# A change to a kernel

A Trainium2 kernel in Tile for eight cores. Each change is traced through the code before it is run; then its result is given, and at the end why.

## The inputs

From the reference program:

~~~python
kernel_name = 'mk_macaron_d1_jaxref_r8_19df3a'
~~~

The reference program's inputs, by name, type and shape, before any split over the cores:

~~~text
L0_attn_x: bfloat16 [2, 1024, 256]
L0_attn_Wq: bfloat16 [256, 256]
L0_attn_Wk: bfloat16 [256, 256]
L0_attn_Wv: bfloat16 [256, 256]
L0_attn_Wo: bfloat16 [256, 256]
L0_attn_Wg1: bfloat16 [256, 16]
L0_attn_Wg2: bfloat16 [16, 256]
L0_attn_norm_weight: bfloat16 [256]
L0_ffn_gate_weight: bfloat16 [32, 256]
L0_ffn_w1: bfloat16 [32, 128, 256]
L0_ffn_w2: bfloat16 [32, 256, 128]
L0_ffn_w3: bfloat16 [32, 128, 256]
L0_ffn_sw1: bfloat16 [256, 256]
L0_ffn_sw2: bfloat16 [256, 256]
L0_ffn_sw3: bfloat16 [256, 256]
~~~

## The kernel

This version passes the check below.

~~~python
import numpy as np
import ml_dtypes
import concourse.bass as bass
import concourse.tile as tile
from concourse import mybir
F32 = mybir.dt.float32
I32 = mybir.dt.int32
BF16 = mybir.dt.bfloat16
F16 = mybir.dt.float16
ALU = mybir.AluOpType
ACTF = mybir.ActivationFunctionType
AX = mybir.AxisListType
P = 128
NH, HD = 16, 16
H = 256
E, I = 32, 128
MAGIC = float(0x5F3759DF)
def input_shard_spec():
    return {"L0_attn_x": (None, ("core_a", "core_b", "hbm"), None)}
def _head(j, half, par):
    return half * 8 + 2 * j + par
def _tables():
    slopes = 2.0 ** (-8.0 * (np.arange(NH) + 1.0) / NH)
    bf = ml_dtypes.bfloat16
    r = np.arange(P)
    d = r % HD
    s = np.arange(P)
    theta = 10000.0 ** (-2.0 * (d % 8) / HD)
    rot = np.zeros((8, P, 2, P), np.float64)
    for c in range(8):
        pos = c * P + np.arange(P)
        ang = (pos[None, :].astype(np.float32) * theta[:, None].astype(np.float32)).astype(np.float64)
        rot[c, :, 0] = np.cos(ang)
        rot[c, :, 1] = np.sin(ang) * np.where(d < 8, -1.0, 1.0)[:, None]
    diff = s[None, :] - s[:, None]
    D = np.zeros((P, 16, P), np.float64)
    for j in range(4):
        for half in range(2):
            for par in range(2):
                h = _head(j, half, par)
                D[:, j * 4 + half * 2 + par] = np.where(diff >= 0, np.exp(-slopes[h] * np.maximum(diff, 0)), 0.0)
    cb = np.zeros((P, 128 + 128 + 256 + 16), np.float64)
    cb[:, 0:128] = np.eye(P)
    cb[:, 128:256] = (r[:, None] // HD) == (r[None, :] // HD)
    for half in range(2):
        sl = slopes[half * 8 + r // HD]
        cb[:, 256 + half * 128 : 384 + half * 128] = np.exp(-sl[:, None] * (s[None, :] + 1.0))
    cb[:, 512:528] = np.exp(-slopes[None, :] * (127.0 - s[:, None]))
    cf = np.zeros((8, P, 18), np.float64)
    for c in range(8):
        for half in range(2):
            sl = slopes[half * 8 + r // HD]
            for slot in range(c):
                cf[c, :, slot * 2 + half] = np.exp(-sl * 128.0 * (c - 1 - slot))
            cf[c, :, 16 + half] = (r % 32 < 16) if half == 0 else (r % 32 >= 16)
    return rot.astype(np.float16), D.astype(np.float16), cb.astype(bf), cf.astype(np.float32)
ARRIVE = {
    "x": 11.1, "cb": 11.7, "gw": 12.6, "ffn_sw1": 13.2, "ffn_sw3": 14.5, "ffn_sw2": 14.9, "rot": 12.8, "cf": 14.1,
    "act": 11.0, "lib": 15.9,
    "w1T0": 12.6, "w3T0": 14.1, "w2T0": 15.8, "w1T1": 17.7, "w3T1": 19.8, "w2T1": 21.9, "w1T2": 24.0, "w3T2": 26.0,
    "w2T2": 28.1, "w1T3": 30.2, "w3T3": 32.3, "w2T3": 34.3, "w1T4": 34.8, "w3T4": 36.0, "w2T4": 37.2, "wk": 37.6,
    "wq": 38.0, "wv": 38.4, "wo": 38.8, "wg1": 39.0, "wg2": 39.3, "nw": 39.7,
    "Dt": 41.5,
}
CHUNK_OF = {e: c for c, (a, b) in enumerate([(0, 4), (4, 12), (12, 20), (20, 28), (28, 32)]) for e in range(a, b)}
EXCH = 0.4
HOLD = 5.0
TOL = 1
SEED = 995337
EVAC = (4, 6, 8)
JIT = 0.5
class Plan:
    LAT = {"V": 0.13, "S": 0.17, "T": 0.2, "G": 0.2, "D": 0.0}
    def __init__(self, engines, tags, start):
        self.engines, self.tags, self.start = engines, tags, start
        self.kind, self.tiles, self.last_w, self.readers = {}, {}, {}, {}
        self.ops, self.ext, self.touch = [], {}, {}
    def buf(self, key, make, tag=None):
        self.kind[key] = (make, tag)
        return key
    def __getitem__(self, key):
        if key not in self.tiles:
            self.tiles[key] = self.kind[key][0]()
        return self.tiles[key]
    def op(self, eng, cost, fn, r=(), w=(), post=0.0, bonus=0.0):
        n = len(self.ops)
        preds = {}
        for k in r:
            if k in self.last_w:
                preds[self.last_w[k]] = True
        for k in w:
            if k in self.last_w:
                preds.setdefault(self.last_w[k], False)
            for q in self.readers.get(k, ()):
                preds.setdefault(q, False)
        preds.pop(n, None)
        for k in r:
            self.readers.setdefault(k, []).append(n)
        for k in w:
            self.last_w[k] = n
            self.readers[k] = []
        new = [k for k in w if k in self.kind and k not in self.touch]
        for k in {*r, *w}:
            self.touch.setdefault(k, []).append(n)
        ready = max([self.ext[k] for k in r if k in self.ext], default=0.0)
        self.ops.append(dict(eng=eng, cost=cost, fn=fn, preds=preds, post=post, bonus=bonus, new=new, ext=ready, w=[*w]))
    def lat(self, p, q, raw):
        a, b = self.ops[p]["eng"], self.ops[q]["eng"]
        if a == b and (a == "T" or not raw):
            return 0.0
        return self.LAT[a] + (self.ops[p]["post"] if raw else 0.0)
    def run(self):
        ops, n = self.ops, len(self.ops)
        succ = [[] for _ in ops]
        for q, o in enumerate(ops):
            for p, raw in o["preds"].items():
                succ[p].append((q, raw))
        pl = [0.0] * n
        for p in range(n - 1, -1, -1):
            pl[p] = ops[p]["cost"] + max([pl[q] + self.lat(p, q, raw) for q, raw in succ[p]], default=ops[p]["post"])
        jit = np.random.RandomState(SEED).uniform(0.0, JIT, n)
        prio = [pl[k] + ops[k]["bonus"] + jit[k] for k in range(n)]
        left = [len(o["preds"]) for o in ops]
        ready = [o["ext"] for o in ops]
        end = [None] * n
        free = dict.fromkeys("VSTGD", self.start)
        live = {t: [] for t in self.tags}
        cand = {e: {k for k in range(n) if not left[k] and ops[k]["eng"] == e} for e in free}
        order = []
        high = [k for k in range(n) if ops[k]["bonus"] >= HOLD]
        asap = [0.0] * n
        def look():
            for k in high:
                if end[k] is None:
                    t = ops[k]["ext"]
                    for p, raw in ops[k]["preds"].items():
                        e = end[p] if end[p] is not None else asap[p] + ops[p]["cost"]
                        t = max(t, e + self.lat(p, k, raw))
                    asap[k] = t
        def slot_time(k):
            t = 0.0
            need = {}
            for key in ops[k]["new"]:
                tag = self.kind[key][1]
                if tag is None:
                    continue
                need[tag] = need.get(tag, 0) + 1
                at = len(live[tag]) + need[tag] - 1 - self.tags[tag]
                if at < 0:
                    continue
                users = self.touch[live[tag][at]]
                if any(end[u] is None for u in users):
                    return None
                t = max([t] + [end[u] + (0.0 if ops[u]["eng"] == ops[k]["eng"] else self.LAT[ops[u]["eng"]]) for u in users])
            return t
        while len(order) < n:
            best = late = None
            look()
            for e, ks in cand.items():
                soon = [(asap[q], prio[q]) for q in high if end[q] is None and ops[q]["eng"] == e]
                starts = {}
                for k in ks:
                    s = slot_time(k)
                    if s is not None:
                        starts[k] = max(free[e], ready[k], s)
                if not starts:
                    continue
                held = {
                    k for k in starts
                    if any(p > prio[k] + 4 and starts[k] <= a < starts[k] + ops[k]["cost"] - TOL for a, p in soon)
                }
                if len(held) == len(starts):
                    k = min(starts, key=starts.get)
                    if late is None or starts[k] < late[0]:
                        late = (starts[k], k)
                    continue
                for k in held:
                    del starts[k]
                lo = min(starts.values()) + 0.02
                k = max((k for k in starts if starts[k] <= lo), key=lambda k: (prio[k], -k))
                if best is None or starts[k] < best[0]:
                    best = (starts[k], k)
            best = best or late
            assert best is not None, "the plan is stuck"
            s, k = best
            o = ops[k]
            cand[o["eng"]].discard(k)
            end[k] = free[o["eng"]] = s + o["cost"]
            for key in o["new"]:
                if self.kind[key][1] is not None:
                    live[self.kind[key][1]].append(key)
            for q, raw in succ[k]:
                left[q] -= 1
                ready[q] = max(ready[q], end[k] + self.lat(k, q, raw))
                if not left[q]:
                    cand[ops[q]["eng"]].add(q)
            order.append((s, k))
        self.end = max(end[k] + ops[k]["post"] for k in range(n))
        self.order = order
        for _, k in order:
            ops[k]["fn"]()
class Pinned:
    def __init__(self, tc, engine):
        self._tc, self._engine = tc, engine
    def __getattr__(self, name):
        call = getattr(self._engine, name)
        return lambda *a, **k: self._tc.keep_in_program_order(call(*a, **k))
def kernel(tc, ins, outs):
    nc = tc.nc
    out = outs[0]
    rot_np, D_np, cb_np, cf_np = _tables()
    rot_d = nc.inline_tensor(rot_np, name="rot_tab")
    D_d = nc.inline_tensor(D_np, name="dec_tab")
    cb_d = nc.inline_tensor(cb_np, name="cb_tab")
    cf_d = nc.inline_tensor(cf_np, name="cf_tab")
    i = {k[3:]: v for k, v in ins.items()}
    with (
        tc.sbuf_pool(name="const", bufs=1) as cp,
        tc.sbuf_pool(name="work", bufs=1) as wp,
        tc.sbuf_pool(name="rot", bufs=4) as rp,
        tc.psum_pool(name="ps", bufs=1) as pp,
    ):
        V, S, T, G = (Pinned(tc, e) for e in (nc.vector, nc.scalar, nc.tensor, nc.gpsimd))
        x = cp.tile([P, 2, H], BF16, name="x")
        nc.sync.dma_start(out=x[:], in_=i["attn_x"].rearrange("b p h -> p b h"))
        cb = cp.tile([P, 528], BF16, name="cb")
        warm = cp.tile([P, 2], BF16, name="warm")
        V.memset(warm[:], 0.0)
        S.dma_start(out=cb[:], in_=cb_d[:, :])
        warm3 = cp.tile([P, 2], BF16, name="warm3")
        S.activation(warm3[:], warm[:], ACTF.Silu)
        ident = cb[:, 0:128]
        bmask = cb[:, 128:256]
        decq = cb[:, 256:512].rearrange("p (f t) -> p f t", f=2)
        deck = cb[:, 512:528]
        gw = cp.tile([E, H], BF16, name="gw")
        S.dma_start(out=gw[:], in_=i["ffn_gate_weight"][:, :])
        sw = {}
        for n in ("ffn_sw1", "ffn_sw3", "ffn_sw2"):
            sw[n] = cp.tile([P, 2, 256], BF16, name=n)
            S.dma_start(out=sw[n][:], in_=i[n].rearrange("(c p) n -> p c n", p=P))
        chunks = [(0, 4), (4, 12), (12, 20), (20, 28), (28, 32)]
        w1f = i["ffn_w1"].rearrange("e i h -> (e i) h")
        w3f = i["ffn_w3"].rearrange("e i h -> (e i) h")
        w2f = i["ffn_w2"].rearrange("e h i -> (e h) i")
        w1m, w3m, w2m = {}, {}, {}
        wq = cp.tile([P, 2, H], BF16, name="wq")
        wk = cp.tile([P, 2, H], BF16, name="wk")
        wv = cp.tile([P, 2, H], BF16, name="wv")
        wo = cp.tile([P, 2, H], BF16, name="wo")
        wg1 = cp.tile([P, 2, HD], BF16, name="wg1")
        wg2 = cp.tile([HD, H], BF16, name="wg2")
        nw = cp.tile([P, 2], BF16, name="nw")
        Dt = cp.tile([P, 16, P], F16, name="Dt")
        for ci, (a, b) in enumerate(chunks):
            n = b - a
            t1 = cp.tile([P, 2, n * 128], BF16, name=f"w1T{ci}")
            t3 = cp.tile([P, 2, n * 128], BF16, name=f"w3T{ci}")
            t2 = cp.tile([P, 1, n * 256], BF16, name=f"w2T{ci}")
            nc.sync.dma_start_transpose(out=t1[:], in_=w1f[a * 128 : b * 128, :])
            nc.sync.dma_start_transpose(out=t3[:], in_=w3f[a * 128 : b * 128, :])
            nc.sync.dma_start_transpose(out=t2[:], in_=w2f[a * 256 : b * 256, :])
            for e in range(a, b):
                o_ = e - a
                w1m[e] = [t1[:, c, o_ * 128 : (o_ + 1) * 128] for c in range(2)]
                w3m[e] = [t3[:, c, o_ * 128 : (o_ + 1) * 128] for c in range(2)]
                w2m[e] = t2[:, 0, o_ * 256 : (o_ + 1) * 256]
        for t, nm in ((wk, "attn_Wk"), (wq, "attn_Wq"), (wv, "attn_Wv"), (wo, "attn_Wo"), (wg1, "attn_Wg1")):
            nc.sync.dma_start(out=t[:], in_=i[nm].rearrange("(c p) n -> p c n", p=P))
        nc.sync.dma_start(out=wg2[:], in_=i["attn_Wg2"][:, :])
        with nc.allow_non_contiguous_dma(reason="256 elements"):
            nc.sync.dma_start(out=nw[:], in_=i["attn_norm_weight"].rearrange("(c p) -> p c", p=P))
        nc.sync.dma_start(out=Dt[:], in_=D_d[:, :, :])
        pid = nc.gpsimd.partition_id()
        rot = cp.tile([P, 2, P], F16, name="rot")
        nc.gpsimd.dma_start(out=rot[:], in_=rot_d[bass.ds(pid, 1)].rearrange("o p a t -> p (o a) t"))
        cf = cp.tile([P, 18], F32, name="cf")
        nc.gpsimd.dma_start(out=cf[:], in_=cf_d[bass.ds(pid, 1)].rearrange("o p a -> p (o a)"))
        warm2 = cp.tile([P, 2], BF16, name="warm2")
        nc.gpsimd.partition_broadcast(warm2[:], warm[0:1, :])
        ones = cp.tile([P, P], BF16, name="ones")
        V.memset(ones[:], 1.0)
        twice = cp.tile([P, P], BF16, name="twice")
        ident16 = cp.tile([P, P], F16, name="ident16")
        A, B_, g = "a", "b", "g"
        tags = {"a": 2, "b": 2, "g": 2, "y0": 1, "y1": 1, "sl": 4, "bs": 4, "m0": 2, "m": 14, "h": 6, "qks": 2, "qku": 2, "pt": 4}
        K = Plan("VSTGD", tags, 10.0)
        for key, at in ARRIVE.items():
            K.ext[key] = at
        def ps(key, tag, shape, dt=F32):
            K.buf(key, lambda: pp.tile(shape, dt, name=key, tag=tag, bufs=tags[tag]), tag)
            return key
        def sb(key, shape, dt=F32, tag=None):
            if tag is None:
                K.buf(key, lambda: wp.tile(shape, dt, name=key))
            else:
                K.buf(key, lambda: rp.tile(shape, dt, name=tag, bufs=tags[tag]), tag)
            return key
        def v(cost, fn, r=(), w=(), **k):
            K.op("V", cost, fn, r, w, **k)
        def s(cost, fn, r=(), w=(), **k):
            K.op("S", cost, fn, r, w, **k)
        def t_(cost, fn, r=(), w=(), **k):
            K.op("T", cost, fn, r, w, **k)
        def bcast(ap, n, shape):
            return ap.rearrange("p (h o) -> p h o", o=1).to_broadcast(shape)
        MM, CM = 0.067, 0.1
        def rsqrt(var_key, var, eps, nm, bonus):
            v64, z, tt, ww, rs = (sb(f"{q}{nm}", [P, 1]) for q in ("v64", "z", "tt", "ww", "rs"))
            b = dict(bonus=bonus)
            v(0.07, lambda: V.tensor_scalar(K[v64][:], var(), eps, 64.0 / 9.0, ALU.add, ALU.mult), [var_key], [v64], **b)
            v(0.07, lambda: V.tensor_scalar(K[z][:].bitcast(I32), K[v64][:].bitcast(I32), -0.5, MAGIC, ALU.mult, ALU.add),
              [v64], [z], **b)
            v(0.19, lambda: V.tensor_scalar(K[tt][:], K[z][:], K[z][:], K[v64][:], ALU.mult, ALU.mult), [z, v64], [tt], **b)
            v(0.07, lambda: V.scalar_tensor_tensor(K[ww][:], K[tt][:], -10.0 / 3.0, K[tt][:], ALU.add, ALU.mult), [tt], [ww], **b)
            v(0.07, lambda: V.scalar_tensor_tensor(K[rs][:], K[ww][:], 5.0, K[z][:], ALU.add, ALU.mult), [ww, z], [rs], **b)
            return rs
        def layernorm(src_key, src, nm, bonus, eps=1e-5):
            st, mv = sb(f"st{nm}", [P, 6]), sb(f"mv{nm}", [P, 2])
            xn, xnT = sb(f"xn{nm}", [P, H], F16), sb(f"xnT{nm}", [P, 2, P], F16)
            v(0.335, lambda: V.bn_stats(out=K[st][:], in_=src()), [src_key], [st], bonus=bonus)
            v(0.075, lambda: V.bn_aggr(out=K[mv][:], in_=K[st][:]), [st], [mv], bonus=bonus)
            rs = rsqrt(mv, lambda: K[mv][:, 1:2], eps, nm, bonus)
            v(0.32, lambda: V.tensor_scalar(K[xn][:], src(), K[mv][:, 0:1], K[rs][:], ALU.subtract, ALU.mult),
              [src_key, mv, rs], [xn], bonus=bonus)
            tp = ps(f"tp{nm}", g, [P, 2, P], F16)
            def tr():
                for c in range(2):
                    T.transpose(K[tp][:, c], K[xn][:, c * P : (c + 1) * P], ident16[:])
            t_(2 * MM, tr, [xn, "ident16"], [tp], bonus=bonus)
            s(0.264, lambda: S.copy(out=K[xnT][:], in_=K[tp][:]), [tp], [xnT], bonus=bonus)
            return xnT, mv, rs
        def gating(L_key, L, scale_key, scale, nm, bonus, dma):
            gs, m8, pen, k8 = (sb(f"{q}{nm}", [P, 8]) for q in ("gs", "m8", "pen", "k8"))
            tmp, th, r1, ex, ce = (sb(f"{q}{nm}", [P, E]) for q in ("tmp", "th", "r1", "ex", "ce"))
            nb, Z, ss, den = (sb(f"{q}{nm}", [P, 1]) for q in ("nb", "Z", "ss", "den"))
            ceb = sb(f"ceb{nm}", [P, E], F16)
            b = dict(bonus=bonus)
            g4 = lambda ap: ap.rearrange("p (g k) -> p g k", k=4)
            sk = [scale_key] if scale_key else []
            v(0.1, lambda: V.tensor_reduce(out=K[gs][:], in_=g4(L()), axis=AX.X, op=ALU.max), [L_key], [gs], **b)
            v(0.08, lambda: V.max(out=K[m8][:], in_=K[gs][:]), [gs], [m8], **b)
            if scale_key:
                v(0.13, lambda: V.tensor_scalar(K[nb][:], K[m8][:, 0:1], scale(), -1.0, ALU.mult, ALU.mult), [m8] + sk, [nb], **b)
            else:
                v(0.07, lambda: V.tensor_scalar(K[nb][:], K[m8][:, 0:1], -scale(), None, ALU.mult), [m8], [nb], **b)
            s(0.2, lambda: S.activation(K[th][:], L(), ACTF.Tanh, bias=K[nb][:], scale=scale()), [L_key, nb] + sk, [th], **b)
            v(0.133, lambda: V.tensor_scalar(K[pen][:], K[gs][:], K[m8][:, 2:3], -1e30, ALU.is_lt, ALU.mult), [gs, m8], [pen], **b)
            v(0.1, lambda: V.tensor_tensor(
                g4(K[tmp][:]), g4(L()), K[pen][:].rearrange("p (g o) -> p g o", o=1).to_broadcast([P, 8, 4]), ALU.add),
              [L_key, pen], [tmp], **b)
            v(0.1, lambda: V.max(out=K[k8][:], in_=K[tmp][:]), [tmp], [k8], **b)
            v(0.085, lambda: V.tensor_scalar(K[r1][:], K[th][:], -1.0, 1.0, ALU.mult, ALU.add), [th], [r1], **b)
            v(0.269, lambda: V.reciprocal(out=K[r1][:], in_=K[r1][:]), [r1], [r1], **b)
            v(0.1, lambda: V.scalar_tensor_tensor(K[ex][:], K[th][:], 1.0, K[r1][:], ALU.add, ALU.mult, accum_out=K[Z][:]),
              [th, r1], [ex, Z], **b)
            v(0.163, lambda: V.scalar_tensor_tensor(
                K[ce][:], K[tmp][:], K[k8][:, 5:6], K[ex][:], ALU.is_ge, ALU.mult, accum_out=K[ss][:]),
              [tmp, k8, ex], [ce, ss], **b)
            v(0.07, lambda: V.scalar_tensor_tensor(K[den][:], K[Z][:], 1e-20, K[ss][:], ALU.mult, ALU.add), [Z, ss], [den], **b)
            v(0.075, lambda: V.reciprocal(out=K[den][:], in_=K[den][:]), [den], [den], **b)
            v(0.146, lambda: V.tensor_scalar(K[ceb][:], K[ce][:], K[den][:], None, ALU.mult), [ce, den], [ceb], **b)
            ct, ceT, row = ps(f"ct{nm}", g, [E, P], F16), sb(f"ceT{nm}", [E, P], F16), f"row{nm[0]}"
            if row not in K.kind:
                sb(row, [1, E * P], F16)
            t_(MM, lambda: T.transpose(K[ct][:], K[ceb][:], ident16[:]), [ceb], [ct], **b)
            s(0.158, lambda: S.copy(out=K[ceT][:], in_=K[ct][:]), [ct], [ceT], **b)
            eng = {"G": nc.gpsimd, "D": nc.sync}[dma]
            K.op(dma, 0.6, lambda: eng.dma_start(out=K[row][:].rearrange("p (e t) -> p e t", e=E), in_=K[ceT][:]),
                 [ceT], [row], post=3.4 if dma == "G" else 1.9, **b)
            bc = []
            for q in range(4):
                key = f"bc{nm[0]}{q}"
                if key not in K.kind:
                    K.buf(key, lambda key=key: wp.tile([P, 8, P], F16, name=key))
                bc.append(key)
                def pb(key=key, q=q):
                    pool_last[0] = G.partition_broadcast(
                        K[key][:].rearrange("p e t -> p (e t)"), K[row][:, q * 1024 : (q + 1) * 1024])
                K.op("G", 0.88, pb, [row, "lib"], [key], **b)
            return bc
        pool_last = [None]
        held = []
        def hold():
            if not held:
                held.append(1)
                tc.hold_ready_signals([list(range(8))], pool_last[0].ins)
        def ffn(t, ph, xnT, bc, evac, bonus):
            y = ps(f"y{ph}{t}", f"y{t}", [P, H])
            b_ = dict(bonus=bonus)
            first = ph == "p"
            if first:
                t_(4 * MM, lambda: T.matmul(K[y][:], lhsT=twice[:], rhs=x[:, t], start=True, stop=False), ["x", "twice"], [y], **b_)
            chain = [f"{q}{ph}{t}" for q in ("ups", "muls", "gates")]
            for ui in ([1, 2, 0] if first else [0, 1, 2]) + [3, 4, 5, 6, 7, 8]:
                n = 2 if ui == 0 else 4
                nm = f"{ph}{t}_{ui}"
                a, b = ps(f"a{nm}", "a", [P, 4, P]), ps(f"b{nm}", "b", [P, 4, P])
                ci = 0 if ui == 0 else CHUNK_OF[ui * 4 - 4]
                for dst, wi in ((a, 0), (b, 1)):
                    def mm(dst=dst, wi=wi, ui=ui, n=n, b=b):
                        K[dst], K[b]
                        for k in range(n):
                            for c in range(2):
                                if ui == 0:
                                    lw = K[("ffn_sw1T", "ffn_sw3T")[wi]][:, c, k * P : (k + 1) * P]
                                else:
                                    lw = (w1m, w3m)[wi][ui * 4 - 4 + k][c]
                                T.matmul(K[dst][:, k], lhsT=lw, rhs=K[xnT][:, c], start=(c == 0), stop=(c == 1))
                    wk_ = ("ffn_sw1T", "ffn_sw3T")[wi] if ui == 0 else f"w{(1, 3)[wi]}T{ci}"
                    t_(2 * n * MM, mm, [xnT, wk_, chain[0]], [a, b, chain[0]] if wi == 0 else [b, chain[0]], **b_)
                sl, m = sb(f"sl{nm}", [P, 4, P], F16, "sl"), sb(f"m{nm}", [P, 4, P], BF16, "m" if ui else "m0")
                s(0.478 if n == 4 else 0.264, lambda a=a, sl=sl, n=n: S.activation(K[sl][:, :n], K[a][:, :n], ACTF.Silu),
                  [a], [sl], **b_)
                src, cost = b, 0.602 if n == 4 else 0.335
                if ui and (evac or ui in EVAC):
                    src, cost = sb(f"bs{nm}", [P, 4, P], F16, "bs"), 0.335
                    s(0.478, lambda src=src, b=b: S.copy(out=K[src][:], in_=K[b][:]), [b], [src], **b_)
                v(cost, lambda m=m, src=src, sl=sl, n=n: V.tensor_tensor(K[m][:, :n], K[src][:, :n], K[sl][:, :n], ALU.mult),
                  [src, sl, chain[1]], [m, chain[1]], **b_)
                h = m
                if ui:
                    h = sb(f"h{nm}", [P, 4, P], BF16, "h")
                    e = ui * 4 - 4
                    v(0.335, lambda h=h, m=m, e=e: V.tensor_tensor(
                        K[h][:], K[m][:], K[bc[e // 8]][:, e % 8 : e % 8 + 4], ALU.mult), [m, bc[e // 8], chain[2]], [h, chain[2]], **b_)
                def down(ui=ui, n=n, h=h):
                    for k in range(n):
                        rw = K["ffn_sw2T"][:, k] if ui == 0 else w2m[ui * 4 - 4 + k]
                        T.matmul(K[y][:], lhsT=K[h][:, k], rhs=rw, start=(ui == 0 and k == 0 and not first), stop=(ui == 8 and k == n - 1))
                t_(2 * n * MM, down, [h, "ffn_sw2T" if ui == 0 else f"w2T{ci}"] + ([y] if ui or first else []), [y], **b_)
            return y
        def attn(t, y, bonus):
            b = dict(bonus=bonus)
            x1 = sb(f"x1{t}", [P, H])
            s(0.264, lambda: S.mul(out=K[x1][:], in_=K[y][:], mul=0.5), [y], [x1], bonus=bonus - 10)
            xnT, _, _ = layernorm(y, lambda: K[y][:], f"{t}b", bonus, 4e-5)
            def proj(w, ws, nm, wkey):
                pj, sk = ps(f"pj{nm}{t}", "a", [P, 2, 2, P]), sb(f"qks{nm}{t}", [P, 2, 2, P], BF16, "qks")
                def mm():
                    for a, ww in enumerate((w, K[ws])):
                        for half in range(2):
                            for c in range(2):
                                T.matmul(
                                    K[pj][:, a, half], lhsT=ww[:, c, half * P : (half + 1) * P], rhs=K[xnT][:, c],
                                    start=(c == 0), stop=(c == 1),
                                )
                t_(8 * CM, mm, [xnT, wkey, ws], [pj], **b)
                s(0.478, lambda: S.activation(K[sk][:], K[pj][:], ACTF.Silu), [pj], [sk], **b)
                u, r = sb(f"qku{nm}{t}", [P, 2, 2, P], BF16, "qku"), sb(f"r{nm}{t}", [P, 2, P], BF16)
                v(0.335, lambda: V.tensor_tensor(
                    K[u][:], K[sk][:], rot[:].rearrange("p a (o t) -> p a o t", o=1).to_broadcast([P, 2, 2, P]), ALU.mult),
                  [sk, "rot"], [u], **b)
                v(0.202, lambda: V.tensor_tensor(K[r][:], K[u][:, 0], K[u][:, 1], ALU.add), [u], [r], **b)
                return r
            kT = proj(wk, "wks", "k", "wk")
            vps, vv = ps(f"vps{t}", g, [P, H]), sb(f"v{t}", [P, H], BF16)
            def vproj():
                for c in range(2):
                    T.matmul(K[vps][:], lhsT=K[xnT][:, c], rhs=wv[:, c], start=(c == 0), stop=(c == 1))
            t_(4 * CM, vproj, [xnT, "wv"], [vps], **b)
            s(0.264, lambda: S.copy(out=K[vv][:], in_=K[vps][:]), [vps], [vv], **b)
            qT = proj(wq, "wqs", "q", "wq")
            kps, kd = ps(f"kps{t}", g, [P, H], BF16), f"kd{t}"
            def ktr():
                for half in range(2):
                    T.transpose(K[kps][:, half * P : (half + 1) * P], K[kT][:, half], ident)
            t_(2 * CM, ktr, [kT], [kps], **b)
            pair = lambda ap, par: ap.rearrange("p (m b e) -> p m b e", b=2, e=HD)[:, :, par]
            def kdec():
                for par in range(2):
                    V.tensor_tensor(
                        pair(K[kd][:, par], par), pair(K[kps][:], par),
                        deck.rearrange("p (m b o) -> p m b o", b=2, o=1)[:, :, par].to_broadcast([P, 8, HD]), ALU.mult,
                    )
            v(0.4, kdec, [kps, "cb", kd], [kd], **b)
            sps, mine, every = ps(f"sps{t}", g, [P, 2, HD]), sb(f"mine{t}", [P, 2, HD]), sb(f"every{t}", [P, 8, 2 * HD])
            def smm():
                for half in range(2):
                    for j in range(4):
                        for par in range(2):
                            c0 = half * P + 32 * j
                            hs = slice(_head(j, half, par) * HD, (_head(j, half, par) + 1) * HD)
                            T.matmul(
                                K[sps][32 * j : 32 * j + 32, half], lhsT=K[kd][:, par, c0 : c0 + 32], rhs=K[vv][:, hs],
                                start=(par == 0), stop=(par == 1), tile_position=(0, 32 * j), skip_group_check=True,
                            )
            t_(0.4, smm, [kd, vv], [sps], **b)
            s(0.1, lambda: S.copy(out=K[mine][:], in_=K[sps][:]), [sps], [mine], **b)
            def exch():
                hold()
                ev, mi = K[every], K[mine]
                with tc.collective(replica_groups=[list(range(8))], shared_outs=[ev[:]], sems=1) as cc:
                    (recv,) = cc.sems
                    cc.remote_dma_broadcast_einops(
                        ev[:], mi[:].rearrange("p f e -> p (f e)"), remote_sem=recv, repeat="R p f -> S p R f"
                    )
                    cc.wait_inc(recv, 16, acquire=[ev[:]])
            K.op("G", 0.9, exch, [mine, "wqs"], [every], post=EXCH, **b)
            qm = []
            for par in range(2):
                key = sb(f"qm{t}{par}", [P, 2, P], BF16)
                s(0.4, lambda key=key, par=par: S.mul(out=K[key][:], in_=K[qT][:], mul=cf[:, 16 + par : 17 + par]),
                  [qT, "cf"], [key], **b)
                qm.append(key)
            qd = sb(f"qd{t}", [P, 2, P], BF16)
            v(0.202, lambda: V.tensor_tensor(K[qd][:], K[qT][:], decq, ALU.mult), [qT, "cb"], [qd], **b)
            g1, g1s, g2, sg = (ps(f"g1{t}", g, [HD, P]), sb(f"g1s{t}", [HD, P], BF16), ps(f"g2{t}", g, [P, H]),
                               sb(f"sg{t}", [P, H]))
            def g1mm():
                for c in range(2):
                    T.matmul(K[g1][:], lhsT=wg1[:, c], rhs=K[xnT][:, c], start=(c == 0), stop=(c == 1))
            t_(2 * CM, g1mm, [xnT, "wg1"], [g1], **b)
            s(0.158, lambda: S.copy(out=K[g1s][:], in_=K[g1][:]), [g1], [g1s], **b)
            t_(2 * CM, lambda: T.matmul(K[g2][:], lhsT=K[g1s][:], rhs=wg2[:], start=True, stop=True), [g1s, "wg2"], [g2], **b)
            s(0.264, lambda: S.activation(K[sg][:], K[g2][:], ACTF.Tanh, scale=0.5), [g2], [sg], **b)
            o = ps(f"o{t}", f"y{t}", [P, H])
            for j in range(4):
                sp, pt = ps(f"sp{t}{j}", "b", [P, 4, P]), sb(f"pt{t}{j}", [P, 4, P], BF16, "pt")
                rows = slice(32 * j, 32 * j + 32)
                def score(rows=rows, sp=sp):
                    for half in range(2):
                        for par in range(2):
                            T.matmul(K[sp][:, half * 2 + par], lhsT=K[kT][rows, half], rhs=K[qm[par]][rows, half],
                                     start=True, stop=True)
                t_(0.45, score, [kT, *qm], [sp], **b)
                src, cost = sp, 0.602
                if j % 2:
                    src, cost = sb(f"spb{t}{j}", [P, 4, P], BF16, "bs"), 0.335
                    s(0.478, lambda src=src, sp=sp: S.copy(out=K[src][:], in_=K[sp][:]), [sp], [src], **b)
                v(cost, lambda pt=pt, src=src, j=j: V.tensor_tensor(
                    K[pt][:], K[src][:], Dt[:, j * 4 : (j + 1) * 4], ALU.mult), [src, "Dt"], [pt], **b)
                def mix(j=j, pt=pt):
                    for half in range(2):
                        for par in range(2):
                            hs = slice(_head(j, half, par) * HD, (_head(j, half, par) + 1) * HD)
                            T.matmul(
                                K[o][:, hs], lhsT=K[pt][:, half * 2 + par], rhs=K[vv][:, hs],
                                start=(j == 0 and half == 0 and par == 0), stop=False, skip_group_check=True,
                            )
                t_(0.25, mix, [pt, vv] + ([o] if j else []), [o], **b)
            wt, sin, sbd = sb(f"wt{t}", [P, 16, HD]), sb(f"sin{t}", [P, 2 * HD]), sb(f"sbd{t}", [P, 2, 8, HD], BF16)
            v(0.335, lambda: V.tensor_tensor(
                K[wt][:], K[every][:].rearrange("p a (b e) -> p (a b) e", b=2),
                cf[:, 0:16].rearrange("p (a o) -> p a o", o=1).to_broadcast([P, 16, HD]), ALU.mult), [every, "cf"], [wt], **b)
            v(0.335, lambda: V.tensor_reduce(
                out=K[sin][:], in_=K[wt][:].rearrange("p (a b) e -> p (b e) a", b=2), axis=AX.X, op=ALU.add), [wt], [sin], **b)
            def sbd_fn():
                for half in range(2):
                    V.tensor_tensor(
                        K[sbd][:, half],
                        K[sin][:, half * HD : (half + 1) * HD].rearrange("p (o e) -> p o e", o=1).to_broadcast([P, 8, HD]),
                        bmask.rearrange("p (h e) -> p h e", e=HD), ALU.mult,
                    )
            v(0.404, sbd_fn, [sin, "cb"], [sbd], **b)
            def inter():
                for half in range(2):
                    T.matmul(
                        K[o][:, half * P : (half + 1) * P], lhsT=K[qd][:, half],
                        rhs=K[sbd][:, half].rearrange("p h e -> p (h e)"), start=False, stop=True, skip_group_check=True,
                    )
            t_(2 * CM, inter, [qd, sbd, o], [o], **b)
            og, sq, ms, v16, z, u, on = (sb(f"{q}{t}", sh, dt) for q, sh, dt in (
                ("og", [P, H], F32), ("sq", [P, H], F32), ("ms", [P, NH], F32), ("mv16", [P, NH], F32), ("mz", [P, NH], F32),
                ("mu", [P, NH], F32), ("on", [P, H], F16)))
            v(0.335, lambda: V.scalar_tensor_tensor(K[og][:], K[sg][:], 1.0, K[o][:], ALU.add, ALU.mult), [sg, o], [og], **b)
            s(0.307, lambda: S.activation(K[sq][:], K[og][:], ACTF.Square), [og], [sq], **b)
            v(0.335, lambda: V.tensor_reduce(
                out=K[ms][:], in_=K[sq][:].rearrange("p (h e) -> p h e", e=HD), axis=AX.X, op=ALU.add), [sq], [ms], **b)
            v(0.077, lambda: V.tensor_scalar(K[v16][:], K[ms][:], 64.0 / 9.0 / HD, 4e-6 * 64.0 / 9.0, ALU.mult, ALU.add),
              [ms], [v16], **b)
            v(0.077, lambda: V.tensor_scalar(K[z][:].bitcast(I32), K[v16][:].bitcast(I32), -0.5, MAGIC, ALU.mult, ALU.add),
              [v16], [z], **b)
            v(0.085, lambda: V.tensor_tensor(K[u][:], K[z][:], K[v16][:], ALU.mult), [z, v16], [u], **b)
            v(0.085, lambda: V.tensor_tensor(K[u][:], K[u][:], K[z][:], ALU.mult), [u, z], [u], **b)
            v(0.085, lambda: V.scalar_tensor_tensor(K[u][:], K[u][:], -10.0 / 3.0, K[u][:], ALU.add, ALU.mult), [u], [u], **b)
            v(0.085, lambda: V.scalar_tensor_tensor(K[z][:], K[u][:], 5.0, K[z][:], ALU.add, ALU.mult), [u, z], [z], **b)
            v(0.335, lambda: V.tensor_tensor(
                K[on][:].rearrange("p (h e) -> p h e", e=HD), K[og][:].rearrange("p (h e) -> p h e", e=HD),
                K[z][:].rearrange("p (h o) -> p h o", o=1).to_broadcast([P, NH, HD]), ALU.mult), [og, z], [on], **b)
            otp, ogT, wops, x2 = (ps(f"otp{t}", g, [P, 2, P], F16), sb(f"ogT{t}", [P, 2, P], F16), ps(f"wops{t}", g, [P, H]),
                                  sb(f"x2{t}", [P, H]))
            def otr():
                for half in range(2):
                    T.transpose(K[otp][:, half], K[on][:, half * P : (half + 1) * P], ident16[:])
            t_(2 * CM, otr, [on], [otp], **b)
            s(0.264, lambda: S.copy(out=K[ogT][:], in_=K[otp][:]), [otp], [ogT], **b)
            def womm():
                for half in range(2):
                    T.matmul(K[wops][:], lhsT=K[ogT][:, half], rhs=K["wos"][:, half], start=(half == 0), stop=(half == 1))
            t_(4 * CM, womm, [ogT, "wos"], [wops], **b)
            v(0.335, lambda: V.tensor_tensor(K[x2][:], K[wops][:], K[x1][:], ALU.add), [wops, x1], [x2], **b)
            return x2
        def finish(t, y, x2, bonus):
            fin, allo = sb(f"fin{t}", [P, H], BF16), sb(f"allo{t}", [P, 8, H], BF16)
            v(0.335, lambda: V.scalar_tensor_tensor(K[fin][:], K[y][:], 0.5, K[x2][:], ALU.mult, ALU.add),
              [y, x2], [fin], bonus=bonus)
            def go():
                fi, al = K[fin], K[allo]
                with tc.collective(replica_groups=[list(range(8))], shared_outs=[al[:]], sems=1) as cc:
                    (recv,) = cc.sems
                    cc.remote_dma_broadcast_einops(al[:], fi[:], remote_sem=recv, repeat="R p f -> S p R f")
                    cc.wait_inc(recv, 16, acquire=[al[:]])
                nc.sync.dma_start(out=out[t].rearrange("(r p) h -> p r h", r=8), in_=al[:])
            K.op("G", 3.5, go, [fin], [allo], post=4.0, bonus=bonus)
        BON = {"f0": 10.0, "f1": 0.0, "a0": 20.0, "a1": 2.0, "h0": 4.0, "h1": 0.0}
        for t in range(2):
            sb(f"kd{t}", [P, 2, H], BF16)
            K.op("G", 0.3, lambda t=t: G.memset(K[f"kd{t}"][:], 0.0), [], [f"kd{t}"])
        xT, gwT, gsn = sb("xT", [P, 2, 256], BF16), sb("gwT", [P, 2, E], BF16), sb("gsn", [P, E])
        s(0.2, lambda: S.mul(out=twice[:], in_=ident, mul=2.0), ["cb", "act"], ["twice"], bonus=2)
        s(0.2, lambda: S.copy(out=ident16[:], in_=ident), ["cb", "act"], ["ident16"], bonus=40)
        lns = []
        for t in range(2):
            lns.append(layernorm("x", lambda t=t: x[:, t], f"{t}a", BON[f"f{t}"] + 4))
        xTp, gwp, gsp = ps("xTp", "a", [P, 2, 256], BF16), ps("gwp", "b", [P, 2, E], BF16), ps("gsp", g, [P, E])
        def xtr():
            for t in range(2):
                for c in range(2):
                    T.transpose(K[xTp][:, c, t * P : (t + 1) * P], x[:, t, c * P : (c + 1) * P], ident)
        def gtr():
            for c in range(2):
                T.transpose(K[gwp][:, c], gw[:, c * P : (c + 1) * P], ident[:E, :E])
        def gsum():
            for c in range(2):
                T.matmul(K[gsp][:], lhsT=ones[:], rhs=K[gwT][:, c], start=(c == 0), stop=(c == 1))
        t_(0.43, xtr, ["x", "cb"], [xTp], bonus=20)
        s(0.478, lambda: S.copy(out=K[xT][:], in_=K[xTp][:]), [xTp, "act"], [xT], bonus=20)
        t_(0.1, gtr, ["gw", "cb"], [gwp], bonus=20)
        s(0.1, lambda: S.copy(out=K[gwT][:], in_=K[gwp][:]), [gwp, "act"], [gwT], bonus=20)
        t_(0.1, gsum, [gwT], [gsp], bonus=20)
        s(0.1, lambda: S.mul(out=K[gsn][:], in_=K[gsp][:], mul=-1.0), [gsp], [gsn], bonus=20)
        for n in ("ffn_sw1", "ffn_sw3", "ffn_sw2"):
            swp, swt = ps(f"{n}p", "b" if n == "ffn_sw3" else "a", [P, 2, 256], BF16), sb(n + "T", [P, 2, 256], BF16)
            def swtr(n=n, swp=swp):
                for ho in range(2):
                    for c in range(2):
                        T.transpose(K[swp][:, c, ho * P : (ho + 1) * P], sw[n][:, ho, c * P : (c + 1) * P], ident)
            t_(0.43, swtr, [n, "cb"], [swp], bonus=10)
            s(0.478, lambda swp=swp, swt=swt: S.copy(out=K[swt][:], in_=K[swp][:]), [swp, "act"], [swt], bonus=10)
        bc1 = []
        for t in range(2):
            _, mv, rs = lns[t]
            Gp, L, hr = ps(f"G{t}", g, [P, E]), sb(f"L{t}", [P, E]), sb(f"hrs{t}", [P, 1])
            bb = BON[f"f{t}"] + 4
            def lmm(t=t, Gp=Gp):
                for c in range(2):
                    T.matmul(K[Gp][:], lhsT=K[xT][:, c, t * P : (t + 1) * P], rhs=K[gwT][:, c], start=(c == 0), stop=(c == 1))
            t_(0.05, lmm, [xT, gwT, gsn], [Gp], bonus=bb)
            v(0.07, lambda hr=hr, rs=rs: V.tensor_scalar(K[hr][:], K[rs][:], 0.5, None, ALU.mult), [rs], [hr], bonus=bb)
            v(0.163, lambda L=L, mv=mv, Gp=Gp: V.scalar_tensor_tensor(
                K[L][:], K[gsn][:], K[mv][:, 0:1], K[Gp][:], ALU.mult, ALU.add), [gsn, mv, Gp], [L], bonus=bb)
            bc1.append(gating(L, lambda L=L: K[L][:], hr, lambda hr=hr: K[hr][:], f"{t}a", bb, "G"))
        for nm, b in (("wks", wk), ("wqs", wq)):
            sb(nm, [P, 2, H], BF16)
            def swap(nm=nm, b=b):
                av = K[nm][:].rearrange("p c (h two e) -> p (c h) two e", two=2, e=8)
                bv = b[:].rearrange("p c (h two e) -> p (c h) two e", two=2, e=8)
                G.tensor_copy(out=av[:, :, 0], in_=bv[:, :, 1])
                pool_last[0] = G.tensor_copy(out=av[:, :, 1], in_=bv[:, :, 0])
            K.op("G", 0.7, swap, [nm[:2]], [nm])
        nwf = sb("nwf", [P, 2])
        sb("wos", [P, 2, H], BF16)
        v(0.07, lambda: V.tensor_copy(out=K[nwf][:], in_=nw[:]), ["nw"], [nwf])
        def wosf():
            for c in range(2):
                V.tensor_scalar(K["wos"][:, c], wo[:, c], K[nwf][:, c : c + 1], None, ALU.mult)
        v(0.4, wosf, ["wo", nwf], ["wos"])
        ys = [ffn(t, "p", lns[t][0], bc1[t], False, BON[f"f{t}"]) for t in range(2)]
        x2s = [attn(t, ys[t], BON[f"a{t}"]) for t in range(2)]
        for t in range(2):
            bo = BON[f"h{t}"]
            xnT, _, _ = layernorm(x2s[t], lambda t=t: K[x2s[t]][:], f"{t}c", BON[f"a{t}"])
            Gp = ps(f"Gc{t}", g, [P, E])
            def lmm(xnT=xnT, Gp=Gp):
                for c in range(2):
                    T.matmul(K[Gp][:], lhsT=K[xnT][:, c], rhs=K["gwT"][:, c], start=(c == 0), stop=(c == 1))
            t_(0.05, lmm, [xnT, gwT], [Gp], bonus=BON[f"a{t}"] + 3)
            bc = gating(Gp, lambda Gp=Gp: K[Gp][:], None, lambda: 0.5, f"{t}c", BON[f"a{t}"] + 3, "D")
            y = ffn(t, "q", xnT, bc, True, bo)
            finish(t, y, x2s[t], bo)
        K.run()
        print('PLAN', K.end - 8.8)
~~~

## The check

Each version is built for the chip and then run in the instruction-level simulator with its race detector on. The run must end, and the outputs must be finite and agree with the reference within bounds. A version can fail by a data race, a semaphore race, a deadlock, NaN or inf, wrong values, a read of memory that it has not written, or a refusal by the build. The simulator fills memory that was never written with NaN and refuses most reads of bytes that still belong to an earlier tile. Tile gives a tile its slot at its first write; tiles of one tag take their slots in the order in which the code first writes them, while other ready work may be reordered; a deadlock over slots is found when the kernel is built. The race detector takes semaphore waits and drains, with what follows from them, as order. Queue order serves between TensorE's matmuls and transposes, except in the row-tile case below; on another engine it does not order a compute instruction's write after an earlier compute instruction's read, whatever the distance. It also counts as data races, when nothing orders them, two engines on one PSUM bank and 32-partition quadrant, reads included; two matmuls from different row tiles of one tiling mode into one bank and quadrant; and two Pool instructions in which different Q7 cores both read or both write the same 16 partitions, the cores being counted from each operand's start partition. A wait on an engine's compute instruction covers its earlier compute instructions. Most reads of SBUF or PSUM bytes last written under another tensor's name are refused, padding included.

## Change 1, to the kernel above

~~~diff
--- before.py
+++ after.py
@@ -306,14 +306,8 @@
             return ap.rearrange("p (h o) -> p h o", o=1).to_broadcast(shape)
         MM, CM = 0.067, 0.1
         def rsqrt(var_key, var, eps, nm, bonus):
-            v64, z, tt, ww, rs = (sb(f"{q}{nm}", [P, 1]) for q in ("v64", "z", "tt", "ww", "rs"))
-            b = dict(bonus=bonus)
-            v(0.07, lambda: V.tensor_scalar(K[v64][:], var(), eps, 64.0 / 9.0, ALU.add, ALU.mult), [var_key], [v64], **b)
-            v(0.07, lambda: V.tensor_scalar(K[z][:].bitcast(I32), K[v64][:].bitcast(I32), -0.5, MAGIC, ALU.mult, ALU.add),
-              [v64], [z], **b)
-            v(0.19, lambda: V.tensor_scalar(K[tt][:], K[z][:], K[z][:], K[v64][:], ALU.mult, ALU.mult), [z, v64], [tt], **b)
-            v(0.07, lambda: V.scalar_tensor_tensor(K[ww][:], K[tt][:], -10.0 / 3.0, K[tt][:], ALU.add, ALU.mult), [tt], [ww], **b)
-            v(0.07, lambda: V.scalar_tensor_tensor(K[rs][:], K[ww][:], 5.0, K[z][:], ALU.add, ALU.mult), [ww, z], [rs], **b)
+            rs = sb(f"rs{nm}", [P, 1])
+            K.op("G", 0.1, lambda: G.tensor_scalar(K[rs][:], var(), eps, -0.5, ALU.add, ALU.pow), [var_key], [rs], bonus=bonus)
             return rs
         def layernorm(src_key, src, nm, bonus, eps=1e-5):
             st, mv = sb(f"st{nm}", [P, 6]), sb(f"mv{nm}", [P, 2])
@@ -392,7 +386,8 @@
             if first:
                 t_(4 * MM, lambda: T.matmul(K[y][:], lhsT=twice[:], rhs=x[:, t], start=True, stop=False), ["x", "twice"], [y], **b_)
             chain = [f"{q}{ph}{t}" for q in ("ups", "muls", "gates")]
-            for ui in ([1, 2, 0] if first else [0, 1, 2]) + [3, 4, 5, 6, 7, 8]:
+            order = [1, 2, 0, 3, 4, 5, 6, 7, 8] if first else [1, 2, 3, 4, 5, 6, 7, 8, 0]
+            for ui in order:
                 n = 2 if ui == 0 else 4
                 nm = f"{ph}{t}_{ui}"
                 a, b = ps(f"a{nm}", "a", [P, 4, P]), ps(f"b{nm}", "b", [P, 4, P])
@@ -427,8 +422,8 @@
                 def down(ui=ui, n=n, h=h):
                     for k in range(n):
                         rw = K["ffn_sw2T"][:, k] if ui == 0 else w2m[ui * 4 - 4 + k]
-                        T.matmul(K[y][:], lhsT=K[h][:, k], rhs=rw, start=(ui == 0 and k == 0 and not first), stop=(ui == 8 and k == n - 1))
-                t_(2 * n * MM, down, [h, "ffn_sw2T" if ui == 0 else f"w2T{ci}"] + ([y] if ui or first else []), [y], **b_)
+                        T.matmul(K[y][:], lhsT=K[h][:, k], rhs=rw, start=(ui == order[0] and k == 0 and not first), stop=(ui == order[-1] and k == n - 1))
+                t_(2 * n * MM, down, [h, "ffn_sw2T" if ui == 0 else f"w2T{ci}"] + ([y] if ui != order[0] or first else []), [y], **b_)
             return y
         def attn(t, y, bonus):
             b = dict(bonus=bonus)
@@ -680,4 +675,3 @@
             y = ffn(t, "q", xnT, bc, True, bo)
             finish(t, y, x2s[t], bo)
         K.run()
-        print('PLAN', K.end - 8.8)
~~~

### Trace

1. The diff, in order.
   - `rsqrt`: five Vector ops and tiles `v64`, `z`, `tt`, `ww` go. One Pool op `G.tensor_scalar(K[rs][:], var(), eps, -0.5, ALU.add, ALU.pow)` writes `rs{nm}` [P,1] F32.
   - `ffn` loop: a list `order`. Phase p is unchanged at 1,2,0,3..8; phase q becomes 1..8,0. It touches PSUM tags a, b, y0, y1 and SBUF tags sl, bs, m, m0, h.
   - `down`: `start`, `stop` and the `[y]` read key on `order[0]` and `order[-1]`.
   - The final `print` goes.

2. Does the new formula give the same quantity? Old: v64 = (var+eps)·64/9, and z is near (3/8)/sqrt(var+eps). Then tt is near 1, and (tt−10/3)·tt+5 is near 8/3; times z that is 1/sqrt(var+eps). New: (var+eps)^−0.5. The eps values 1e-5 and 4e-5 still arrive, and no 64/9 factor remains for any reader to undo. `hr` is still 0.5·rs. The value agrees and is not less exact.

3. Is the operand legal on Pool? The Trainium skill's PSUM page bars GpSimd from PSUM. `layernorm` is called with `src` in PSUM for the b norms (`K[y][:]`), but `rsqrt` receives only `lambda: K[mv][:, 1:2]`, and `mv` is an `sb` tile. Output `rs` is SBUF F32, all 128 partitions from 0. Immediates are floats. Whether `pow` is accepted on this engine, the Trainium skill does not say; the printed lines show nothing against it. A small risk stays open. With variance plus positive eps the base is positive, so no NaN comes from the power.

4. Who writes and reads `rs` and `mv`? `V.bn_aggr` writes both columns of `mv`; the Pool op reads column 1; Vector's `xn` op reads `mv[:, 0:1]` and `rs` as pointer scalars, both F32. In `Plan` the op has r=[mv], w=[rs], and `xn` lists `rs`. On the chip Tile tracks the tiles and puts a semaphore each way. `rs` is written once per name (0a,1a,0b,1b,0c,1c), so no rewrite follows an earlier read.

5. Could different Q7 cores clash? The new op's operands start at partition 0, so core k handles 16k..16k+15 on both input and output. Its neighbours on Pool include the `kd` memsets, the `partition_broadcast`s, the swaps and the exchanges. None writes `rs` or `mv`, and its input comes from Vector under a wait. It does not read what another Pool op wrote, so the skill's GPSIMD warning about consecutive Pool instructions finds no pair.

6. Can Pool's in-order queue lock? The exchange waits on Pool: `cc.wait_inc(recv, 16, ...)`. Suppose `rs1b` comes behind exchange 0. Exchange 0 needs only `mine0` and `wqs` on every core, and the cores run the same plan with a fixed `SEED`. Its send comes before its `cc.wait_inc`, and `mine0` does not depend on `rs1b`. Suppose `rs1c` comes behind `go` of t=0: that needs `fin0`, from `y` q0 and `x20`, none of which reads `rs1c`. The emission order is a topological order over these reads and writes, so no Pool op precedes its own producer.

7. Does `hold()` still name an earlier instruction? `pool_last[0]` is set by `pb` and by `swap`; `exch` lists `"wqs"`, so at least one swap was emitted before. The new op does not set `pool_last`, so the held signals wait on an instruction already ahead in the queue. That place closes.

8. Phase q accumulation, run by hand for t=0. First trip ui=1: k=0 has `start = (1 == 1 and k == 0 and not first)` true, k=1..3 false. That clears the written bits of y0's bank and overwrites; the other columns of the bank are unused. Middle trip ui=5: start false, stop false, adds. Last trip ui=0, n=2: k=0 adds, k=1 has `stop` true. Total 8·4+2 matmuls, every expert and both shared blocks once. Is any earlier start left, say at ui=0? `order[0]` is 1 there, so no.

9. Phase p: `first` is true, so start is always false in `down`; the group opens with the `twice` matmul. `order[-1]` is 8, as in the old stop. Unchanged in effect. `order` is a local of each `ffn` call, not rebound later in that call, and each deferred lambda sees its own list.

10. Plan dependencies of the new order. For q ui=1 `[y]` is absent from the reads, and w=[y] makes that op the one that claims tag y0; the rest read and write y, a serial chain. `finish` reads y, whose last writer is the ui=0 down. The final value is complete before `fin`. TensorE's queue order serves the chain besides.

11. Can slots jam now that ui=0 is last? Each q takes eight `m` tiles against 14, six `h`, four `sl` and four `bs`. Before `bc` arrives q0 can hold eight m; p1's m tiles drain through bc of t=1 from its first gating, which needs no tile of q0. Then bc of c0 frees q0's m in order 1..8; h frees through `down` in the same order. For q1, eight m added to q0's eight exceed 14, but q0's gates depend on nothing of q1. `m0`, two slots: q0's takes the slot after p0's, freed by p0's ui=0 down long before. Tag a also serves `pj` and b also `sp`; those wait on Silu and copies of q0 that need only sl, bs and m, each able to drain. No circle appears.

12. Does the changed op count reshuffle the jitter into a stuck plan? `jit` has length n, so priorities differ, and the assertion remains. `slot_time` refuses only unfinished users, and `late` takes held candidates. With step 11 showing every tag can drain, this closes as far as the printed lines allow. Tile's first writes follow the same emission order.

13. PSUM banks: a and b tiles are 4·128·4 = 2048 bytes, one bank; y tiles get their own bank. For ui=0 in q, `src` stays b, so Vector reads one PSUM input and `sl` from SBUF: legal. Tracked tiles order reads and the next slot's matmuls.

14. Forecast: the riskiest new access is the Pool read of `mv[:, 1:2]` with `pow`; it is SBUF-only by `lambda: K[mv][:, 1:2]`, ordered by Tile, and equal in value by step 2. The start flag at ui=1 is consistent with the first matmul actually issued. What remains is the builder's view of `pow` on Pool and an unlucky plan order. A pass is expected.

Verdict before the run: it passes the check (chance of passing: 82 in 100).

### Result

The version was refused by the build.

~~~text
AssertionError: tensor_scalar on nc.gpsimd: op0=add and op1=pow must each be one of bypass, add, subtract, mult, max, min, is_equal, is_gt, is_ge, is_le, is_lt, the Pool engine's TENSOR_SCALAR op set (neuron-cc: NCC_IXCG966 "Instruction engine check failed (Pool)"; a bit-vector op pair is a Vector-engine-only form there, NCC_IBIR766). not_equal and the bit-vector ops run on nc.vector.tensor_scalar; divide, pow, mod and abs_max on neither engine's tensor_scalar
~~~

## Trying a fix

The message refuses tensor_scalar on nc.gpsimd because op1=pow is outside the Pool op set; op0=add is inside it. Only the new line in rsqrt, `G.tensor_scalar(K[rs][:], var(), eps, -0.5, ALU.add, ALU.pow)`, issues that pair, and every layernorm reaches it. Step 3 left the point open. The message also rules pow out of nc.vector.tensor_scalar, so exchanging G for V is no cure. A repair must form the inverse root from add and mult alone. The former magic-number seed and cubic correction do so. The seed's int32 views stay on Vector, where the original kernel used them; the correction goes to Pool, keeping work off Vector as intended. No other printed line uses pow, and the changed q order is not named.

~~~diff
--- before.py
+++ after.py
@@ -307,6 +307,17 @@
         MM, CM = 0.067, 0.1
         def rsqrt(var_key, var, eps, nm, bonus):
-            rs = sb(f"rs{nm}", [P, 1])
-            K.op("G", 0.1, lambda: G.tensor_scalar(K[rs][:], var(), eps, -0.5, ALU.add, ALU.pow), [var_key], [rs], bonus=bonus)
+            v64, z, zz, tt, wa, ww, wb, rs = (sb(f"{q}{nm}", [P, 1]) for q in ("v64", "z", "zz", "tt", "wa", "ww", "wb", "rs"))
+            b = dict(bonus=bonus)
+            v(0.07, lambda: V.tensor_scalar(K[v64][:], var(), eps, 64.0 / 9.0, ALU.add, ALU.mult), [var_key], [v64], **b)
+            v(0.07, lambda: V.tensor_scalar(K[z][:].bitcast(I32), K[v64][:].bitcast(I32), -0.5, MAGIC, ALU.mult, ALU.add),
+              [v64], [z], **b)
+            def refine():
+                G.tensor_tensor(K[zz][:], K[z][:], K[z][:], ALU.mult)
+                G.tensor_tensor(K[tt][:], K[zz][:], K[v64][:], ALU.mult)
+                G.tensor_scalar(K[wa][:], K[tt][:], -10.0 / 3.0, None, ALU.add)
+                G.tensor_tensor(K[ww][:], K[wa][:], K[tt][:], ALU.mult)
+                G.tensor_scalar(K[wb][:], K[ww][:], 5.0, None, ALU.add)
+                G.tensor_tensor(K[rs][:], K[wb][:], K[z][:], ALU.mult)
+            K.op("G", 0.6, refine, [z, v64], [rs], **b)
             return rs
         def layernorm(src_key, src, nm, bonus, eps=1e-5):
~~~

Pool now gets only add and mult, on float32 SBUF tiles starting at partition 0, so the named refusal has no source. The arithmetic follows the original order. Each intermediate has its own tile, and Tile orders the Pool chain by semaphores. Six norms add eighteen tiny tiles beyond the original count, little against SBUF. The remaining risk is the reshuffled plan: a changed operation count alters jitter, and the q order could expose a slot or race fault. Chance of passing: 82 in 100.

The patched version passed the check.

The run confirms that the add and mult chain on Pool is accepted and that the changed q order passes the check; the patched version was not run on a chip. The patch cures the fault: the refused form is gone and `rs` still holds the inverse root. It gives up the single Pool instruction: two Vector ops return and six Pool ops follow. The try said too much with "must form the inverse root from add and mult alone": the message limits only the tensor_scalar ops, and the Trainium skill's ScalarE page gives another form, Vector's reciprocal followed by a `Sqrt` ACTIVATE. No other printed line needs mending.

## Why change 1 failed

The deciding rule comes from the build's message: both ALU ops of a Pool tensor_scalar must belong to that instruction's listed set, and SBUF operands do not make an op outside it legal. Before the change, `rsqrt` ran wholly on Vector and used only add and mult. The assertion is raised when `K.run()` calls the first planned `rsqrt` lambda, so memory and synchronisation play no part.

On a chip. The build refuses this version, so no program exists and nothing reaches a chip.

The trace in hindsight. Step 3 went wrong where it said of `pow` that "the printed lines show nothing against it." It checked memory, partitions and dtype, then let an unverified ALU op stand as a small risk. The printed code gave a hint, not proof: the old `rsqrt` builds an inverse square root from a bitcast with `MAGIC` and mult/add steps, the norm in `attn` does the same, and no instruction of the kernel before the change uses `ALU.pow`. The exact op set is known only from the message.

Step 14 named "`pow` on Pool" as part of what remained, yet forecast a pass; the place was found and underweighted.

Step 2 holds: the two formulas give the same quantity, and the patched version returns to the older one. Step 6 has a false premise: it says that the exchange waits on Pool at `cc.wait_inc(recv, 16, ...)`. `cc.wait_inc(recv, 16, acquire=[ev[:]])` only declares that `recv` will gain 16 and itself holds no engine; this core's later reads and writes of `every` wait for the count. Its finding that Pool's queue does not lock stands without that wait.

The refusal tested neither Tile's slots nor the `start` steps. The patched version keeps the new q order and passed, which agrees with steps 8 and 11.

To carry over. When a change moves arithmetic to a Pool tensor_scalar, check each ALU op against that instruction's accepted set as well as the operands' memory; `pow` is in neither Pool's nor Vector's tensor_scalar set.
